# A change to a kernel

A Trainium2 kernel in raw Bass. Each change is traced through the code before it is run; then its result is given, and at the end why.

## The inputs

From the reference program:

~~~python
kernel_name = 'mk_decoder_preln_d2_seqx_r8_a4a921'
~~~

The reference program's inputs, by name, type and shape:

~~~text
x: float32 [4, 256, 128]
ctx_1024: float32 [4, 256, 128]
mask_BxS_ik0: int32 [4, 256]
L0_attn_Wq: float32 [128, 128]
L0_attn_bq: float32 [128]
L0_attn_Wk: float32 [128, 128]
L0_attn_bk: float32 [128]
L0_attn_Wv: float32 [128, 128]
L0_attn_bv: float32 [128]
L0_attn_Wo: float32 [128, 128]
L0_attn_bo: float32 [128]
L0_attn_proj: float32 [32, 8]
L0_xattn_wq: float32 [128, 128]
L0_xattn_bq: float32 [128]
L0_xattn_wk: float32 [128, 128]
L0_xattn_bk: float32 [128]
L0_xattn_wv: float32 [128, 128]
L0_xattn_bv: float32 [128]
L0_xattn_wo: float32 [128, 128]
L0_xattn_bo: float32 [128]
L0_ffn_q_nw: float32 [255, 128]
L0_ffn_q_nb: float32 [255]
L0_ffn_q_w1: float32 [256, 128, 16]
L0_ffn_q_b1: float32 [256, 16]
L0_ffn_q_w2: float32 [256, 16, 128]
L0_ffn_q_b2: float32 [256, 128]
L0_ffn_k_nw: float32 [255, 128]
L0_ffn_k_nb: float32 [255]
L0_ffn_k_w1: float32 [256, 128, 16]
L0_ffn_k_b1: float32 [256, 16]
L0_ffn_k_w2: float32 [256, 16, 128]
L0_ffn_k_b2: float32 [256, 128]
L0_ffn_v_nw: float32 [255, 128]
L0_ffn_v_nb: float32 [255]
L0_ffn_v_w1: float32 [256, 128, 16]
L0_ffn_v_b1: float32 [256, 16]
L0_ffn_v_w2: float32 [256, 16, 128]
L0_ffn_v_b2: float32 [256, 128]
L0_ffn_f_nw: float32 [255, 128]
L0_ffn_f_nb: float32 [255]
L0_ffn_f_w1: float32 [256, 128, 16]
L0_ffn_f_b1: float32 [256, 16]
L0_ffn_f_w2: float32 [256, 16, 128]
L0_ffn_f_b2: float32 [256, 128]
L1_attn_Wq: float32 [128, 128]
L1_attn_Wk: float32 [128, 128]
L1_attn_Wv: float32 [128, 128]
L1_attn_Wo: float32 [128, 128]
L1_xattn_Wq: float32 [128, 128]
L1_xattn_Wk: float32 [128, 128]
L1_xattn_Wv: float32 [128, 128]
L1_xattn_Wo: float32 [128, 128]
L1_xattn_bo: float32 [128]
L1_ffn_gamma: float32 [128]
L1_ffn_wq: float32 [1024, 128]
L1_ffn_keys: float32 [8, 32, 2, 64]
L1_ffn_table_down: float32 [8192, 128]
L1_ffn_table_up: float32 [8192, 128]
~~~

## The kernel

This version passes the check below. Parts that the changes do not touch are left out, as marked.

~~~python
import concourse.bass as bass
from concourse import mybir
from contextlib import ExitStack
B, S, E, H = 4, 256, 128, 16
D = E // H
P = 128
SUB = S // P
T = B * SUB
M = 4 * D
HG = P // M
DEPTH = 8
LEAVES = 2 ** DEPTH
# ... lines 13 to 26 left out
ROWS = P // D
BIG = 1.0e30
VW = 32
def decoder_program(nc, x_in, ctx_in, mask_in, attn_w, attn_bias, proj_t, node_w, node_b,
                    tab1_q, tab1_k, tab1_v, tab1_f, tab2_q, tab2_k, tab2_v, tab2_f,
                    gamma_in, peer_wq, peer_keys, table_down, table_up, out):
    f32, bf16 = mybir.dt.float32, mybir.dt.bfloat16
    i32, u32 = mybir.dt.int32, mybir.dt.uint32
    ALU = mybir.AluOpType
    ACT = mybir.ActivationFunctionType
    AX = mybir.AxisListType
    RMAX = bass.bass_isa.ReduceOp.max
    stack = ExitStack()
    with stack:
        def sb(name, shape, dt=f32):
            return stack.enter_context(nc.sbuf_tensor(name, shape, dt))
        def sem(name):
            return stack.enter_context(nc.semaphore(name))
        BANK = 512
        psum = stack.enter_context(nc.psum_tensor("psum", [P, 8 * BANK], f32))
        def bank(k, a=0, b=BANK):
            return psum[:, k * BANK + a:k * BANK + b]
# ... lines 49 to 54 stand in the diff
        keys_sb = sb("keys_sb", [P, 8, 2 * PK])
        down_sb = sb("down_sb", [P, EXPERTS])
        up_sb = sb("up_sb", [P, EXPERTS // P, P])
        maskrow = sb("maskrow", [P, B * S])
        identf = sb("identf", [P, P])
        identb = sb("identb", [P, P], bf16)
        ones = sb("ones", [3, S], bf16)
        zeros = sb("zeros", [P, 4 * S], bf16)
        head16 = sb("head16", [P, H])
        half16 = sb("half16", [P, H])
        projb = sb("projb", [P, M])
        feat_w = sb("feat_w", [P, H, M])
        blockm = sb("blockm", [P, HG, D + 1])
        causal_q = sb("causal_q", [P, P], bf16)
        causal_k = sb("causal_k", [P, P], bf16)
        halves = sb("halves", [P, 2, T])
        even_ids = sb("even_ids", [P, LEAVES // 2])
# ... lines 72 to 81 left out
        qk_f = [sb(f"qk_f{i}", [P, 2, S]) for i in range(2)]
        resid_f = sb("resid_f", [P, 2, S])
        parts = [sb(f"parts{i}", [P, 3, 2, S], bf16) for i in range(2)]
        vaug = [sb(f"vaug{i}", [P, SUB, H, VW]) for i in range(4)]
        rowmax = [sb(f"rowmax{i}", [P, SUB, H]) for i in range(2)]
        negmax = sb("negmax", [P, SUB, H])
        remax = sb("remax", [P, SUB, H])
        mparts = [sb(f"mparts{i}", [P, SUB, 3, H], bf16) for i in range(2)]
        mt = [sb(f"mt{i}", [3 * H, S], bf16) for i in range(2)]
        o_sb = arena3[:, 2048:3072].rearrange("p (g n) -> p g n", n=S)
        rsum = sb("rsum", [P, SUB, H])
        o_n = sb("o_n", [P, SUB, P])
        o_t = sb("o_t", [P, S])
        o_rf = [o_t[:, :], o_n[:, :, :].rearrange("p s e -> p (s e)")]
        arena = sb("arena", [P, 17408])
        aw = arena[:, :].bitcast(bf16)
        probs = ([arena3[:, i * 512:(i + 1) * 512] for i in range(HG)]
                 + [arena[:, 12288 + i * 512:12800 + i * 512] for i in range(HG)])
        STK = H * 2 * S
# ... lines 101 to 106 stand in the diff
        leaf2 = [arena[:, i:i + ROW2] for i in (ROW2, 4 * ROW2 + 2 * ROW1, 3 * ROW2 + 2 * ROW1, 2 * ROW2 + ROW1, 0)]
        zk = arena[:, 12288:16384].rearrange("p (t c) -> p t c", t=T)
        qf_t = arena2[:, 0:4096].rearrange("p (t g n) -> p t g n", t=T, g=HG)
        zq = arena3[:, 0:1024]
        eq = arena3[:, 1024:2048]
        kf = [k.rearrange("p (s c) -> p s c", s=SUB) for k in (arena3[:, 2048:3072], arena[:, 16384:17408])]
        sq = sb("sq", [P, 2, S])
        ctx_m = [sb(f"ctx_m{i}", [P, 2, HG, M]) for i in range(2)]
        picked2 = sb("picked2", [P, EXPERTS])
        mask_i = picked2[:, :].bitcast(i32)
        stab = sb("stab", [P, 2, H])
        kmax = sb("kmax", [P, T])
        kmax1 = sb("kmax1", [P, 1])
        kmaxg = sb("kmaxg", [P, 1])
        nkmax = sb("nkmax", [P, 1])
        fx = sb("fx", [P, T, P])
        ctx_rows = fx[:, :, :]
# ... lines 124 to 143 left out
        sim = arena[:, 2048:6144].rearrange("p (t g k) -> p t g k", t=T, g=2 * PH)
        hg = arena[:, 6144:14336].rearrange("p (c n) -> p c n", c=8)
        grid = [arena[:, 14336 + i * 1024:15360 + i * 1024] for i in range(3)]
# ... lines 147 to 159 left out
        in_x, in_w, in_ctx = sem("in_x"), sem("in_w"), sem("in_ctx")
# ... lines 161 to 165 left out
        xt_ps, xt_ready = sem("xt_ps"), sem("xt_ready")
        qk_ps, qk_ready, v_ps, v_ready = sem("qk_ps"), sem("qk_ready"), sem("v_ps"), sem("v_ready")
        part0_ready, part1_ready, parts_ready = sem("part0_ready"), sem("part1_ready"), sem("parts_ready")
        stk_ready = [sem(f"stk_ready{i}") for i in range(3)]
        max_in = [sem(f"max_in{i}") for i in range(3)]
        clear_ready = [sem(f"clear_ready{i}") for i in range(3)]
        pad_ready = [sem(f"pad_ready{i}") for i in range(3)]
        rows_ps, rows_max = sem("rows_ps"), sem("rows_max")
        mparts_ready, mt_ps, mt_ready = sem("mparts_ready"), sem("mt_ps"), sem("mt_ready")
        cols_ps, probs_ready, pv_ps = sem("cols_ps"), sem("probs_ready"), sem("pv_ps")
        o_ready, ot_ps, ot_ready = sem("o_ready"), sem("ot_ps"), sem("ot_ready")
        y_ps, x_ready = sem("y_ps"), sem("x_ready")
        ddq_ps, hn_ps = sem("ddq_ps"), sem("hn_ps")
        sq_ready, dd_ps, zq_ready, zk_ready = sem("sq_ready"), sem("dd_ps"), sem("zq_ready"), sem("zk_ready")
        eq_ready, qft_ps, qft_ready = sem("eq_ready"), sem("qft_ps"), sem("qft_ready")
        kmax_ready, kmax_all, nkmax_ready = sem("kmax_ready"), sem("kmax_all"), sem("nkmax_ready")
        ke_ready, kf_ready, cx_ps, cx_ready = sem("ke_ready"), sem("kf_ready"), sem("cx_ps"), sem("cx_ready")
# ... lines 183 to 188 stand in the diff
        dec_ready, idx_ready, leaf_done = sem("dec_ready"), sem("idx_ready"), sem("leaf_done")
        rows1_in = [sem(f"rows1_in{i}") for i in range(RING1)]
        rows2_in = [sem(f"rows2_in{i}") for i in range(RING2)]
        scaled, leaf_kept, leaf_added = sem("scaled"), sem("leaf_kept"), sem("leaf_added")
        fs_ps, fmax_ready = sem("fs_ps"), sem("fmax_ready")
        att_ready, at_ps, at_ready, fy_ps, fy_ready = (sem("att_ready"), sem("at_ps"), sem("at_ready"),
                                                       sem("fy_ps"), sem("fy_ready"))
        fyt_ps, fyt_ready, lgf_ps, decf_ready, idxf_ready = (sem("fyt_ps"), sem("fyt_ready"), sem("lgf_ps"),
                                                             sem("decf_ready"), sem("idxf_ready"))
        fh_ready, fg_ready = sem("fh_ready"), sem("fg_ready")
        pv2, pp2, px_ready, pxt_ps, pxt_ready = (sem("pv2"), sem("pp2"), sem("px_ready"), sem("pxt_ps"),
                                                 sem("pxt_ready"))
        wt_ps, wt_ready, wf_ps, wf_ready = sem("wt_ps"), sem("wt_ready"), sem("wf_ps"), sem("wf_ready")
        unit_ps, unit_ready, sim_ps, sim_ready = sem("unit_ps"), sem("unit_ready"), sem("sim_ps"), sem("sim_ready")
        grid_ready, e_ready, picked_ready, mix_ps = sem("grid_ready"), sem("e_ready"), sem("picked_ready"), sem("mix_ps")
        tdif_ready, texp_ready, trec_ready, diag_ready = (sem("tdif_ready"), sem("texp_ready"), sem("trec_ready"),
                                                          sem("diag_ready"))
# ... lines 206 to 214 left out
        def stage(n):
            return n // B
# ... lines 217 to 223 left out
        def split_bias(engine, link, a, b):
            p, src, w = bias_p[:, a:b], bias_sb[:, a:b], bias_w[:, a:b]
            link(engine.tensor_copy(w, src))
            link(engine.tensor_scalar(p, w, identf[0:3, 0:1], None, ALU.mult))
            for j in (1, 2):
                link(engine.tensor_tensor(src, src, w, ALU.subtract))
                link(engine.tensor_copy(w, src))
                if j == 2:
                    link(engine.tensor_scalar(w, w, identf[0:3, 2:3], None, ALU.mult))
                else:
                    link(engine.scalar_tensor_tensor(out=p, in0=w, scalar=identf[0:3, 1:2], in1=p,
                                                     op0=ALU.mult, op1=ALU.add))
            link(engine.tensor_tensor(p, p, w, ALU.add))
# ... lines 237 to 259 left out
        def finish_sp(sp):
            out_t = out.rearrange("b (s p) e -> p (b s) e", p=P)
            for t in range(T):
                sp.wait_ge(tile_ready, t + 1)
                sp.dma_start(out_t[:, t, :], x[:, t, :]).then_inc(out_done, 16)
            sp.wait_ge(out_done, 16 * T)
# ... lines 266 to 276 left out
        VECTOR_AT = {("route", 1): 1, ("norm", 1): 4, ("route", 2): 10, ("weigh", 0): 10, ("attend", 0): 11,
                     ("route", 3): 16, ("weigh", 1): 17, ("route_f", 0): 17, ("attend", 1): 20, ("route_f", 1): 23,
                     ("weigh", 2): 24, ("attend", 2): 25, ("route_f", 2): 25, ("weigh", 3): 27, ("attend", 3): 28,
                     ("route_f", 3): 29, ("next", NEXT[0]): 29, ("moments", NEXT[1]): 31, ("scale", NEXT[1]): 32,
# ... lines 281 to 283 left out
                for step, at in spots.items():
                    if at == g:
                        yield step
                if g < len(ORDER):
                    yield "leaf", g
        def last_tree(g):
            return ORDER[g][2] == 3
        def leaves_upto(g, last):
            return len([i for i in range(g + 1) if last_tree(i) == last])
        UNITS = 2 * B
        def unit_bank(u):
            return psum[:, (4 + u % 2 * 2) * BANK:(6 + u % 2 * 2) * BANK]
        def px_of(b):
            return px_t[b // 2][:, b % 2 * S:(b % 2 + 1) * S]
        TABS1, TABS2 = [tab1_q, tab1_k, tab1_v, tab1_f], [tab2_q, tab2_k, tab2_v, tab2_f]
        block = stack.enter_context(nc.Block())
        @block.sync
# ... lines 301 to 306 stand in the diff
            sp.dma_start(mask_i, mask_in.rearrange("b s -> (b s)").partition_broadcast(P)).then_inc(in_ctx, 16)
            sp.dma_start(w_sb[:, 4:16, :], attn_w[4:16].rearrange("a i o -> i a o")).then_inc(in_ctx, 16)
            sp.dma_start(nodes_sb[:, :, :], node_w).then_inc(in_tab, 16)
            sp.dma_start(nbias_sb, node_b.partition_broadcast(3)).then_inc(in_tab, 16)
            sp.dma_start(gamma_sb[:, :], gamma_in.partition_broadcast(P)).then_inc(in_keys, 16)
            sp.dma_start(wq_sb[:, :], peer_wq).then_inc(in_keys, 16)
            sp.dma_start(down_sb[:, :], table_down).then_inc(in_keys, 16)
            sp.dma_start(up_sb[:, :, :], table_up.rearrange("(c p) e -> p c e", p=P)).then_inc(in_keys, 16)
            sp.wait_ge(zeros_done, 2)
            for side in range(2):
                for h in range(PH):
                    r, c = (h % 2) * PD, side * 4 + h // 2
                    sp.dma_start(keys_sb[r:r + PD, c, (h % 2) * PK:(h % 2 + 1) * PK],
                                 peer_keys[side, h]).then_inc(in_keys, 16)
            def place(n):
                if n - 3 >= B:
                    sp.wait_ge(cols_ps, (n - 3 - B + 1) * H)
                if n - run_of(n)[0] < 3:
                    sp.wait_ge(clear_ready[n % 3], 1 if n < 2 * B else 2)
                sp.dma_start(max_rows[n % 3][:, :, 0, :],
                             zeros[0:3, 0:S].unsqueeze(1).to_broadcast([3, H, S])).then_inc(stk_ready[n % 3], 16)
                for part, ready in enumerate((part0_ready, part1_ready, parts_ready)):
                    sp.wait_ge(ready, n - B + 1)
                    for r, term in enumerate(TERMS):
                        for w in range(2):
                            if term[w] == part:
                                sp.dma_start(stk[n % 3][r:P:ROWS, :, w, :],
                                             parts[n % 2][:, part, w, :]).then_inc(stk_ready[n % 3], 16)
            def place_max(n):
                sp.wait_ge(mt_ready, n - B + 1)
                sp.dma_start(max_rows[n % 3][:, :, 0, :], mt[n % 2][:, :]).then_inc(max_in[n % 3], 16)
            def fixed(n):
                sp.wait_ge(clear_ready[n % 3], 1 if n < 2 * B else 2)
                sp.dma_start(max_rows[n % 3][:, :, 1, :],
                             ones[:, :].unsqueeze(1).to_broadcast([3, H, S])).then_inc(pad_ready[n % 3], 16)
            def run(first, last):
                if first == B:
                    sp.wait_ge(consts, 1)
                    sp.wait_ge(ctxt_ready, 2)
                    sp.wait_ge(mask_ready, 1)
                    sp.wait_ge(bias_ready, 2)
# ... lines 348 to 360 left out
            finish_sp(sp)
        @block.gpsimd
        def _(pool):
# ... lines 364 to 366 left out
            link(nc.gpsimd.memset(identf[:, :], 0.0))
            link(nc.gpsimd.affine_select(out=identf[:, :], in_=identf[:, :], compare_op=ALU.not_equal, fill=1.0,
                                         base=0, pattern=[[-1, P]], channel_multiplier=1))
            link(nc.gpsimd.tensor_copy(identb[:, :], identf[:, :]))
            link(nc.gpsimd.memset(ones[:, :], 1.0))
# ... lines 372 to 374 left out
            for j in range(D):
# ... lines 376 to 378 left out
            link(nc.gpsimd.affine_select(out=blockm[:, :, :], in_=blockm[:, :, :], compare_op=ALU.is_ge, fill=0.0,
                                         base=0, pattern=[[-M, HG], [0, D + 1]], channel_multiplier=1))
            link(nc.gpsimd.affine_select(out=blockm[:, :, :], in_=blockm[:, :, :], compare_op=ALU.is_ge, fill=0.0,
                                         base=M - 1, pattern=[[M, HG], [0, D + 1]], channel_multiplier=-1))
# ... lines 383 to 386 left out
            def squares(n):
                pool.wait_ge(qk_ready, n + 1)
                if n >= 1:
                    pool.wait_ge(hn_ps, n)
                nc.gpsimd.tensor_tensor(sq[:, :, :], qk_f[n % 2][:, :, :], qk_f[n % 2][:, :, :], ALU.mult).then_inc(sq_ready, 1)
            def split(n):
                q = qk_f[n % 2][:, :, :]
                p = parts[n % 2]
                pool.wait_ge(qk_ready, n + 1)
                if n - 2 >= B:
                    pool.wait_ge(stk_ready[(n - 2) % 3], 16 * 13 * placed(n - 2))
                if stage(n) == 1:
                    b = batch(n)
                    link(nc.gpsimd.tensor_tensor(qk_f[n % 2][:, 0, :], qk_f[n % 2][:, 0, :],
# ... lines 401 to 418 left out
            def clear(i):
                nc.gpsimd.memset(arena[:, i * (STK // 2):(i + 1) * (STK // 2)], 0.0).then_inc(clear_ready[i], 1)
# ... lines 421 to 515 left out
            pool.wait_ge(bias_ready, 2)
# ... lines 517 to 521 left out
            p = bias_p[:, 9 * P:NB]
            for j in range(3):
                row = identf[0:3, j:j + 1].to_broadcast([3, 4 * NODES])
# ... lines 525 to 530 left out
            nc.gpsimd.tensor_copy(nbias_w[:, 0:1], p[:, 0:1]).then_inc(nbias_ready, 1)
            ffn()
            run(*RUNS[1])
            peer()
        @block.scalar
        def _(act):
            link = chain(act, act_step)
            def copy(o, i, s):
                nc.scalar.activation(o, i, ACT.Copy).then_inc(s, 1)
            def evac_x(n):
                act.wait_ge(xt_ps, n + 1)
                if n >= 2:
                    act.wait_ge(v_ps, n - 1)
                copy(xn_t[n % 2][:, :], bank(4, 0, S), xt_ready)
            def evac_qk(n):
                act.wait_ge(qk_ps, n + 1)
                if n >= B + 2:
# ... lines 548 to 556 stand in the diff
                if n >= 4:
                    if n - 4 < B:
                        act.wait_ge(cx_ps, n - 3)
                    else:
                        act.wait_ge(pv_ps, B + (n - 3 - B) * H)
                copy(vaug[n % 4][:, :, :, 0:D],
                     bank(4, S, 2 * S).rearrange("p (s h d) -> p s h d", s=SUB, h=H), v_ready)
            def evac_qkv(n):
                evac_qk(n)
                evac_v(n)
            def evac_ot(n):
                act.wait_ge(ot_ps, n - B + 1)
                act.wait_ge(y_ps, n)
                copy(o_t[:, :], bank(tail_bank(n), 0, S), ot_ready)
            def evac_o(n):
                act.wait_ge(pv_ps, B + (n - B + 1) * H)
                if n > B:
                    act.wait_ge(or_ps, n - B)
                copy(o_sb[:, :, :], psum[:, 6 * BANK:8 * BANK].rearrange("p (g n) -> p g n", n=S), osb_ready)
            def evac_mt(n):
                act.wait_ge(mt_ps, n - B + 1)
                if n - 2 >= B:
                    act.wait_ge(max_in[(n - 2) % 3], 16 * placed(n - 2))
                copy(mt[n % 2][:, :], mt_bank, mt_ready)
            def exps(n, h):
                act.wait_ge(cols_ps, (n - B) * H + h + 1)
                k = (n - B) * H + h
                if k >= 2 * HG and k % HG == 0:
# ... lines 585 to 590 stand in the diff
                if n + 1 < B:
                    evac_x(n + 1)
                    evac_qkv(n + 1)
                else:
                    act.wait_ge(wt_ps, 1)
                    copy(wq_sb[:, 0:BANK], bank(4), wt_ready)
                    copy(wq_sb[:, BANK:2 * BANK], bank(5), wt_ready)
                act.wait_ge(zq_ready, n + 1)
                if n >= 1:
                    act.wait_ge(qft_ps, SUB * n)
                nc.scalar.activation(eq, zq, ACT.Exp).then_inc(eq_ready, 1)
                for s in range(SUB):
                    act.wait_ge(qft_ps, SUB * n + s + 1)
                    nc.scalar.activation(qf_t[:, SUB * n + s, :, :], bank(6).rearrange("p (g n) -> p g n", g=HG),
                                         ACT.Copy, bias=1e-4).then_inc(qft_ready, 1)
            act.wait_ge(nkmax_ready, 1)
            for n in range(B):
                if n == 2:
                    act.wait_ge(wf_ps, 1)
                    copy(fold_w, bank(5), wf_ready)
                    for half in range(2):
                        act.wait_ge(ctxt_ps, half + 1)
                        copy(ctx_t[:, half * BANK:(half + 1) * BANK], bank(2 + 4 * half), ctxt_ready)
                if n >= 2:
                    act.wait_ge(cx_ps, n - 1)
                nc.scalar.activation(kf[n % 2], zk[:, SUB * n:SUB * n + SUB, :], ACT.Exp,
                                     bias=nkmax[:, 0:1]).then_inc(ke_ready, 1)
# ... lines 618 to 651 left out
            def evac_fx(b):
                act.wait_ge(fxt_ps, b + 1)
                copy(fx_t[:, :], bank(4 if b else 3, 0, S), fxt_ready)
            def evac_px(i):
                act.wait_ge(pxt_ps, i + 1)
                copy(px_t[i], bank(3), pxt_ready)
            def evac_sims(t):
                act.wait_ge(sim_ps, t + 1)
                copy(sim[:, t, :, :], bank(t % 2).rearrange("p (g k) -> p g k", k=PK), sim_ready)
# ... lines 661 to 665 left out
            def ffn():
                def keep(g):
                    b, s, f = ORDER[g]
                    act.wait_ge(leaf_done, g + 1)
                    copy(fval[b % 2][:, s, :] if f == 2 else fqk_t[b % 2][:, f, s * P:s * P + P],
                         bank(6 + g % 2, 0, P), leaf_kept)
                kept = 0
                for what, i in steps(SCALAR_AT):
# ... lines 674 to 678 left out
                    elif what == "leaf":
# ... lines 680 to 684 left out
                        for l in range(LW):
# ... lines 686 to 690 left out
                            a = nc.scalar.activation(w, w, ACT.Copy, scale=hact[i % 2][:, l:l + 1])
                            if l % 4 == 3:
                                a.then_inc(scaled, 1)
                    elif what == "weigh":
                        act.wait_ge(fmax_ready, i + 1)
                        for s in range(SUB):
                            nc.scalar.activation(att[:, s, :], bank(5, s * S, s * S + S), ACT.Exp, bias=fneg[:, s:s + 1],
                                                 scale=float(E) ** -0.5, accum_out=fsum[:, s:s + 1]).then_inc(att_ready, 1)
                    elif what == "mix":
                        act.wait_ge(at_ps, i + 1)
                        copy(att_t[:, :, :], bank(5).rearrange("p (c n) -> p c n", c=4), at_ready)
                    elif what == "turn_f":
                        act.wait_ge(fyt_ps, i + 1)
                        copy(fy_t[:, :], bank(4, 0, S), fyt_ready)
            def peer():
# ... lines 706 to 716 left out
                def diagonals(t, a, b):
# ... lines 718 to 720 left out
                    for h in range(a, b):
                        i = nc.scalar.activation(diag[t % 2][:, h, :], identf[:, :], ACT.Copy,
                                                 scale=trec[t % 2][:, h:h + 1])
                    i.then_inc(diag_ready, 1)
                top_exp(0)
                for t in range(T):
                    for h in range(PH):
# ... lines 728 to 731 left out
                        nc.scalar.activation(psum[:, (4 + 2 * (k % 2)) * BANK:(6 + 2 * (k % 2)) * BANK], grid[k % 3],
                                             ACT.Exp, bias=tneg[:, t, h:h + 1]).then_inc(e_ready, 1)
# ... lines 734 to 747 left out
        def _(dve):
            link = chain(dve, dve_step)
            def moments_of(n):
# ... lines 751 to 753 left out
                elif stage(n) == 2:
# ... lines 755 to 782 left out
            def onorm(n):
# ... lines 784 to 786 left out
                for s in range(SUB):
                    o4 = bank(5 - s).rearrange("p (h c) -> p h c", c=VW)
                    link(nc.vector.reciprocal(rsum[:, s, :].unsqueeze(2), o4[:, :, D:D + 1]))
                    i = nc.vector.tensor_tensor(o_n[:, s, :].rearrange("p (h d) -> p h d", d=D), o4[:, :, 0:D],
                                                rsum[:, s, :].unsqueeze(2).to_broadcast([P, H, D]), ALU.mult)
# ... lines 792 to 798 left out
            def row_max(n, h):
                k = (n - B) * H + h
                dve.wait_ge(rows_ps, k + 1)
                if stage(n) == 2:
# ... lines 803 to 805 left out
                    i = nc.vector.tensor_reduce(rowmax[n % 2][:, :, h], bank(k % 2).rearrange("p (s n) -> p s n", s=SUB),
                                                AX.X, ALU.max)
                i.then_inc(rows_max, 1)
            def max_parts(n):
                dve.wait_ge(rows_max, (n - B + 1) * H)
                if n - 2 >= B:
                    dve.wait_ge(mt_ps, n - 1 - B)
                mp = mparts[n % 2]
                link(nc.vector.tensor_scalar(negmax[:, :, :], rowmax[n % 2][:, :, :], -1.0, None, ALU.mult))
                link(nc.vector.tensor_copy(mp[:, :, 0, :], negmax[:, :, :]))
                link(nc.vector.tensor_tensor(remax[:, :, :], negmax[:, :, :], mp[:, :, 0, :], ALU.subtract))
                link(nc.vector.tensor_copy(mp[:, :, 1, :], remax[:, :, :]))
                nc.vector.tensor_tensor(mp[:, :, 2, :], remax[:, :, :], mp[:, :, 1, :], ALU.subtract).then_inc(mparts_ready, 1)
                dve.wait_ge(mparts_ready, n - B + 1)
            for i in range(4):
                link(nc.vector.memset(vaug[i][:, :, :, :], 0.0))
                i = nc.vector.memset(vaug[i][:, :, :, D:D + 1], 1.0)
# ... lines 823 to 831 stand in the diff
                if n + 1 < B:
                    norm(n + 1)
                dve.wait_ge(ddq_ps, n + 1)
                if n >= 1:
                    dve.wait_ge(eq_ready, n)
                ddq = psum[:, 0:2 * BANK].rearrange("p (g m) -> p g m", m=M)
                ddk = psum[:, 2 * BANK:4 * BANK].rearrange("p (g m) -> p g m", m=M)
                half_norm = bank(7, 0, 64).rearrange("p (w s h) -> p w (s h)", w=2, s=SUB)
                sv = stab[:, :, :].rearrange("p s h -> p (s h)")
                link(nc.vector.tensor_reduce(sv, ddq, AX.X, ALU.max))
                dve.wait_ge(hn_ps, n + 1)
                link(nc.vector.tensor_tensor(sv, half_norm[:, 0, :], sv, ALU.add))
                nc.vector.tensor_tensor(zq.rearrange("p (g m) -> p g m", m=M), ddq,
                                        sv.unsqueeze(2).to_broadcast([P, 2 * H, M]), ALU.subtract).then_inc(zq_ready, 1)
                dve.wait_ge(dd_ps, n + 1)
                nc.vector.tensor_reduce(kmax[:, SUB * n:SUB * n + SUB],
                                        psum[:, 2 * BANK:4 * BANK].rearrange("p (s c) -> p s c", s=SUB), AX.X, ALU.max)
                dve.wait_ge(zq_ready, n + 1)
                link(nc.vector.tensor_copy(sv, half_norm[:, 1, :]))
# ... lines 851 to 859 stand in the diff
            nc.vector.tensor_scalar(maskrow[:, :], mask_i, 0.0, None, ALU.not_equal).then_inc(mask_ready, 1)
            dve.wait_ge(kmax_all, 1)
            nc.vector.tensor_scalar(nkmax[:, :], kmaxg[:, :], -1.0, None, ALU.mult).then_inc(nkmax_ready, 1)
            def key_features(n):
                dve.wait_ge(ke_ready, n + 1)
                nc.vector.tensor_scalar(kf[n % 2], kf[n % 2], 1e-4, None, ALU.add).then_inc(kf_ready, 1)
            def own_blocks(n):
                dve.wait_ge(cx_ps, n + 1)
                if n >= 2:
                    dve.wait_ge(pv_ps, n - 1)
                c4 = context_bank(n).rearrange("p (g h c) -> p g h c", g=HG, c=D + 1)
                own = blockm[:, :, 0:D].unsqueeze(1).to_broadcast([P, HG, HG, D])
                for side, src in enumerate((c4[:, :, :, 0:D], c4[:, :, :, D:D + 1].to_broadcast([P, HG, HG, D]))):
                    i = nc.vector.tensor_tensor(ctx_m[n % 2][:, side, :, :].rearrange("p g (h d) -> p g h d", d=D),
                                                src, own, ALU.mult)
                i.then_inc(cx_ready, 1)
            key_features(0)
# ... lines 877 to 916 left out
            def moments(src, a, b):
                for t in range(a, b):
                    i = nc.vector.bn_stats(fstats[:, t, :], src[:, t, :])
# ... lines 920 to 923 left out
            def scale(src, r, a, b):
                for t in range(a, b):
                    i = nc.vector.tensor_scalar(fx[:, t, :], src[:, t, :], fmean[:, t, 0:1], r[:, t:t + 1],
                                                ALU.subtract, ALU.mult)
                return i
            def ffn_norm(part, a, b):
# ... lines 930 to 932 left out
                link(scale(x, fpow[1], a, b))
                moments(fx, a, b)
                nc.vector.tensor_scalar(fpow[0][:, a:b], fmean[:, a:b, 1], float(E) / (E - 1), None,
# ... lines 936 to 939 left out
                scale(fx, fpow[3], a, b).then_inc(fx_ready, 1)
# ... lines 941 to 959 left out
            def hidden(g):
                b, s, f = ORDER[g]
                src = fy[b][:, s, :] if f == 3 else fx[:, SUB * b + s, :]
# ... lines 963 to 966 left out
                for l in range(LW):
                    w = r[:, l * E:(l + 1) * E]
                    i = nc.vector.tensor_tensor_reduce(w, w, src, 1.0, r[:, LW * E + l:LW * E + l + 1], ALU.mult, ALU.add,
# ... lines 970 to 976 left out
            def score_max(b):
                dve.wait_ge(fs_ps, b + 1)
                link(nc.vector.tensor_reduce(frow[:, :], bank(5).rearrange("p (s n) -> p s n", s=SUB), AX.X, ALU.max))
                nc.vector.tensor_scalar(fneg[:, :], frow[:, :], -float(E) ** -0.5, None, ALU.mult).then_inc(fmax_ready, 1)
# ... lines 981 to 990 left out
            def ffn():
                for what, i in steps(VECTOR_AT):
# ... lines 993 to 1000 left out
                    elif what == "scale":
# ... lines 1002 to 1016 left out
            def peer_norm(part, a, b):
# ... lines 1018 to 1021 left out
                link(scale(x, fpow[1], a, b))
# ... lines 1023 to 1026 left out
                nc.vector.tensor_scalar(q, q, float(E), None, ALU.mult).then_inc(pv2, 1)
# ... lines 1028 to 1030 left out
                link(nc.vector.tensor_scalar(n, n, float(E) ** 0.5, None, ALU.mult))
# ... lines 1032 to 1036 left out
            def best8(out, src, n):
                for g in range(n):
                    i = nc.vector.max(out[g], src[g])
# ... lines 1040 to 1101 left out
                            elif h == 1:
                                choose(t + 1, 2)
                        if t >= 1 and h == 2:
                            mix(t - 1)
                        if t + 2 < T and h in (3, 4):
                            candidates(t + 2, h - 3)
                        if t >= 1 and h == 5:
                            add(t - 1)
                        if t + 1 < T and h == 5:
                            weight_sum(t + 1)
                mix(T - 1)
                add(T - 1)
            run(*RUNS[0])
            ffn()
            run(*RUNS[1])
            peer()
        @block.tensor
# ... lines 1119 to 1133 stand in the diff
                if n >= 1:
                    pe.wait_ge(v_ready, n)
                if n == B:
                    pe.wait_ge(wf_ready, 1)
                if tails_ahead(n):
                    pe.wait_ge(ot_ready, tails_ahead(n))
                for s in range(SUB):
                    i = nc.tensor.transpose(bank(4, s * P, s * P + P), xn[n % 3][:, s, :], identf[:, :])
                i.then_inc(xt_ps, 1)
            def kv_of(n):
                return ctx_t[:, batch(n) * S:(batch(n) + 1) * S] if stage(n) in (1, 3) else xn_t[n % 2][:, :]
            def pre_qk(n):
                a = stage(n)
                pe.wait_ge(xt_ready, n + 1)
                if n >= 1:
                    pe.wait_ge(qk_ready, n)
                if tails_ahead(n):
                    pe.wait_ge(x_ready, tails_ahead(n))
# ... lines 1152 to 1164 stand in the diff
                pre_qk(n)
                pre_v(n)
            def turn_out(n):
                pe.wait_ge(osb_ready, n - B + 1)
                pe.wait_ge(x_ready, n)
                pe.wait_ge(v_ready, pres_ahead(n))
                pe.wait_ge(mt_ready, min(n + 2, run_of(n)[1] + 1) - B)
                pe.wait_ge(qk_ready, min(n + 4, run_of(n)[1] + 1))
                for s in range(SUB):
                    for g in range(H // 4):
                        i = nc.tensor.transpose(bank(5 - s, g * P, g * P + P), o_sb[:, g, s * P:s * P + P], identf[:, :])
                i.then_inc(or_ps, 1)
            def tail_a(n):
                pe.wait_ge(o_ready, n - B + 1)
                for s in range(SUB):
                    i = nc.tensor.transpose(bank(tail_bank(n), s * P, s * P + P), o_n[:, s, :], identf[:, :])
                i.then_inc(ot_ps, 1)
            def tail_b(n):
                pe.wait_ge(ot_ready, n + 1)
                if n >= 1:
                    pe.wait_ge(x_ready, n)
# ... lines 1186 to 1192 stand in the diff
            def score_rows(n, h):
                k = (n - B) * H + h
                if h == 0:
                    pe.wait_ge(stk_ready[n % 3], 16 * 13 * placed(n))
                if k >= 2:
                    pe.wait_ge(rows_max, k - 1)
                if h == 0 and n - run_of(n)[0] < 3:
                    pe.wait_ge(pad_ready[n % 3], 16 * (1 if n < 2 * B else 2))
                q, kk = stk[n % 3][:, h, 0, :], stk[n % 3][:, h, 1, :]
                o, causal = bank(k % 2), stage(n) == 2
                if causal:
                    nc.tensor.matmul(diagonal_of(k % 2), identb[:, :], causal_q[:, :].unsqueeze(1).to_broadcast([P, 2, P]),
                                     start=True, stop=False, skip_group_check=True)
                for s in range(SUB):
                    keys = P if causal and s == 0 else S
                    r = P if causal and s else s * S
                    i = nc.tensor.matmul(o[:, r:r + keys], q[:, s * P:s * P + P], kk[:, 0:keys], start=not causal, stop=True,
                                         skip_group_check=causal)
                i.then_inc(rows_ps, 1)
            def score_cols(n, h):
# ... lines 1213 to 1218 left out
                causal = stage(n) == 2
# ... lines 1220 to 1227 left out
            def values(n, g):
# ... lines 1229 to 1234 left out
                for c in range(SUB):
                    q0 = P if stage(n) == 2 and c else 0
                    for j in range(HG):
                        o = psum[32 * j:32 * j + VW, 6 * BANK + g * S + q0:6 * BANK + g * S + S]
                        i = nc.tensor.matmul(o, vaug[n % 4][:, c, g * HG + j, :],
                                             probs[(k + j) % (2 * HG)][:, c * S:c * S + S - q0],
                                             start=(c == 0), stop=(c == SUB - 1))
                        if c == SUB - 1:
                            i.then_inc(pv_ps, 1)
            def max_turn(n):
                pe.wait_ge(mparts_ready, n - B + 1)
                first, last = run_of(n)
                pe.wait_ge(qk_ready, min(n + 2, last + 1))
                pe.wait_ge(x_ready, max(n - 1, first))
                for s in range(SUB):
                    i = nc.tensor.transpose(mt_bank[:, s * P:s * P + P],
# ... lines 1251 to 1260 stand in the diff
                    pe.wait_ge(feat_ready, 1)
                if n >= 1:
                    pe.wait_ge(zk_ready if w else zq_ready, n)
                pe.wait_ge(qk_ready, n + 1)
                fw = feat_w[:, :, :].rearrange("p h m -> p (h m)")
                for s in range(SUB):
                    i = nc.tensor.matmul(bank(2 * w + s), qk_f[n % 2][:, w, s * P:s * P + P], fw, start=True, stop=True)
                i.then_inc(dd_ps if w else ddq_ps, 1)
            def half_norms(n):
                pe.wait_ge(sq_ready, n + 1)
                if n >= 1:
                    pe.wait_ge(zk_ready, n)
                for w in range(2):
                    for s in range(SUB):
                        j = (w * SUB + s) * H
                        i = nc.tensor.matmul(bank(7, j, j + H), sq[:, w, s * P:s * P + P], half16[:, :], start=True, stop=True)
                i.then_inc(hn_ps, 1)
            def turn_q(n, s):
# ... lines 1279 to 1281 left out
                for g in range(HG):
                    j = (s * HG + g) * P
                    i = nc.tensor.transpose(bank(6, g * P, g * P + P), eq[:, j:j + P], identf[:, :])
                i.then_inc(qft_ps, 1)
            def fold_turn():
                pe.wait_ge(in_keys, 320)
                pe.wait_ge(v_ready, B)
                pe.wait_ge(qk_ready, B)
                for c in range(8):
                    i = nc.tensor.transpose(bank(4 + c // 4, c % 4 * P, c % 4 * P + P), wq_sb[:, c * P:(c + 1) * P], identf[:, :])
# ... lines 1292 to 1316 left out
            def keys_values(n):
# ... lines 1318 to 1324 left out
                for g in range(HG):
                    for s in range(SUB):
                        i = nc.tensor.matmul(context_bank(n)[:, g * 36:g * 36 + 36], kf[n % 2][:, s, g * P:g * P + P],
                                             vaug[n % 4][:, s, g * HG:g * HG + HG, 0:D + 1],
# ... lines 1329 to 1333 left out
            for t in range(T):
                j = (2 + 4 * (t // 4)) * BANK + t % 4 * P
                i = nc.tensor.transpose(psum[:, j:j + P], ctx_rows[:, t, :], identf[:, :])
# ... lines 1337 to 1352 left out
            for n in range(B):
# ... lines 1354 to 1358 left out
                if n == 2:
                    pe.wait_ge(bias_ready, 2)
# ... lines 1361 to 1363 left out
            def run(first, last):
# ... lines 1365 to 1370 left out
                pre_qk(first + 2)
                for n in range(first, last + 1):
                    for h in range(H):
# ... lines 1374 to 1376 left out
                        for what, m in pres_at(n, h, last):
                            if what == "x":
                                pre_x(m)
                            elif what == "qk":
                                pre_qk(m)
# ... lines 1382 to 1414 left out
            def logits(s, f, src, o):
                o = o[:, 0:NODES]
                nc.tensor.matmul(o, src[:, s * P:s * P + P], nodes_sb[:, f, :], start=True, stop=False)
                n0 = 9 * P + f * NODES
                return nc.tensor.matmul(o, ones[0:3, 0:P], bias_of(n0, n0 + NODES), start=False, stop=True)
            def turn_fx(b):
# ... lines 1421 to 1423 left out
                for s in range(SUB):
                    j = (4 if b else 3) * BANK + s * P
                    i = nc.tensor.transpose(psum[:, j:j + P], fx[:, SUB * b + s, :], identf[:, :])
# ... lines 1427 to 1438 left out
            def ffn():
                pe.wait_ge(ot_ready, 2 * B)
                def leaf(g):
# ... lines 1442 to 1447 left out
                    for l in range(LW + 1):
# ... lines 1449 to 1451 left out
                        ab = (w, identf[:, :]) if f < 2 else (identf[:, :], w)
                        i = nc.tensor.matmul(o, *ab, start=(l == 0), stop=(l == LW and f < 3))
                    if f == 3:
                        i = nc.tensor.matmul(o, identf[:, :], fy[b][:, s, :], start=False, stop=True)
                    i.then_inc(leaf_done, 1)
                for what, b in steps(TENSOR_AT):
# ... lines 1458 to 1473 left out
                    elif what == "mix":
                        pe.wait_ge(att_ready, SUB * (b + 1))
                        for s in range(SUB):
                            for c in range(SUB):
                                j = (s * SUB + c) * P
                                i = nc.tensor.transpose(bank(5, j, j + P), att[:, s, c * P:c * P + P], identf[:, :])
# ... lines 1480 to 1488 left out
                    elif what == "turn_f":
# ... lines 1490 to 1492 left out
                        for s in range(SUB):
                            i = nc.tensor.transpose(bank(4, s * P, s * P + P), fy[b][:, s, :], identf[:, :])
# ... lines 1495 to 1499 left out
            def turn_px(i):
                pe.wait_ge(px_ready, i + 1)
                for t in range(2 * SUB):
                    j = 3 * BANK + t * P
                    j = nc.tensor.transpose(psum[:, j:j + P], fx[:, 2 * SUB * i + t, :], identf[:, :])
# ... lines 1505 to 1563 left out
def kernel(**a):
# ... lines 1565 to 1568 left out
    def by_width(w):
        return w.reshape(w.shape[:-1] + (H, D)).swapaxes(-1, -2).reshape(w.shape)
# ... lines 1571 to 1577 left out
    bias = [by_width(a["L0_attn_bq"]), by_width(a["L0_attn_bk"]), a["L0_attn_bv"], a["L0_attn_bo"],
# ... lines 1579 to 1586 left out
    ins = {
        "x_in": a["x"], "ctx_in": a["ctx_1024"], "mask_in": a["mask_BxS_ik0"],
        "attn_w": np.stack(ws), "attn_bias": np.concatenate(bias),
# ... lines 1590 to 1608 left out
~~~

## The check

Each version is built for the chip and then run in the instruction-level simulator with its race detector on. The run must end, and the outputs must be finite and agree with the reference within bounds. A version can fail by a data race, a semaphore race, a deadlock, NaN or inf, wrong values, a read of memory that it has not written, or a refusal by the build. The simulator fills memory that was never written with NaN and refuses most reads of bytes that still belong to an earlier tile. The race detector takes semaphore waits and drains, with what follows from them, as order. Queue order serves between TensorE's matmuls and transposes, except in the row-tile case below; on another engine it does not order a compute instruction's write after an earlier compute instruction's read, whatever the distance. It also counts as data races, when nothing orders them, two engines on one PSUM bank and 32-partition quadrant, reads included; two matmuls from different row tiles of one tiling mode into one bank and quadrant; and two Pool instructions in which different Q7 cores both read or both write the same 16 partitions, the cores being counted from each operand's start partition. A wait on an engine's compute instruction covers its earlier compute instructions. Most reads of SBUF or PSUM bytes last written under another tensor's name are refused, padding included.

## Change 1, to the kernel above

~~~diff
--- before.py
+++ after.py
@@ -49,6 +49,7 @@
         w_sb = sb("w_sb", [P, 16, P])
         NB = 9 * P + 4 * NODES
         bias_p = sb("bias_p", [3, NB], bf16)
+        bias_c = sb("bias_c", [P, 6])
         nodes_sb = sb("nodes_sb", [P, 4, NODES])
         gamma_sb = sb("gamma_sb", [P, P])
         wq_sb = sb("wq_sb", [P, 2 * PH * PD])
@@ -101,6 +102,7 @@
         stk = [aw[:, i * STK:(i + 1) * STK].rearrange("p (h w n) -> p h w n", h=H, w=2)
                for i in range(3)]
         max_rows = [i[NT:NT + 2 * ROWS + 1:ROWS] for i in stk]
+        bias_r = arena[0:9, 2048:2048 + P]
         bias_sb, bias_w = arena[0:3, 0:9 * P], arena[0:3, 9 * P:9 * P + 9 * P // 2].bitcast(bf16)
         nbias_sb, nbias_w = arena2[0:3, 4096:5116], sb("nbias_w", [3, 4 * NODES], bf16)[:, :]
         leaf1 = [arena[:, i:i + ROW1] for i in (2 * ROW2, 5 * ROW2 + 2 * ROW1, 3 * ROW2 + ROW1)]
@@ -183,6 +185,7 @@
         dve_step, act_step, pool_step = sem("dve_step"), sem("act_step"), sem("pool_step")
         out_done = sem("out_done")
         nbias_ready = sem("nbias_ready")
+        bias_ps, columns_ready = sem("bias_ps"), sem("columns_ready")
         bias_ready, osb_ready, or_ps = sem("bias_ready"), sem("osb_ready"), sem("or_ps")
         fv, fp, fx_ready, fxt_ps, fxt_ready, lg_ps = (sem("fv"), sem("fp"), sem("fx_ready"), sem("fxt_ps"),
                                                       sem("fxt_ready"), sem("lg_ps"))
@@ -301,6 +304,7 @@
         def _(sp):
             sp.dma_start(x[:, :, :], x_in.rearrange("b (s p) e -> p (b s) e", p=P)).then_inc(in_x, 16)
             sp.dma_start(w_sb[:, 0:4, :], attn_w[0:4].rearrange("a i o -> i a o")).then_inc(in_w, 16)
+            sp.dma_start(bias_r, attn_bias.rearrange("(a p) -> a p", p=P)).then_inc(in_w, 16)
             sp.dma_start(bias_sb, attn_bias.partition_broadcast(3)).then_inc(in_w, 16)
             sp.dma_start(projb[:, :], proj_t).then_inc(in_w, 16)
             sp.dma_start(ctx_rows, ctx_in.rearrange("b (s p) e -> p (b s) e", p=P)).then_inc(in_ctx, 16)
@@ -548,9 +552,15 @@
                     act.wait_ge(parts_ready, n - B - 1)
                 elif n >= 2:
                     act.wait_ge(dd_ps, min(n - 1, B))
-                scale = float(D) ** -0.25 if stage(n) == 0 else 1.0
-                nc.scalar.activation(qk_f[n % 2][:, :, :], bank(5).rearrange("p (w n) -> p w n", w=2),
-                                     ACT.Copy, scale=scale).then_inc(qk_ready, 1)
+                if stage(n) < 2:
+                    act.wait_ge(columns_ready, 1)
+                    for w in range(2):
+                        i = nc.scalar.activation(qk_f[n % 2][:, w, :], bank(5, w * S, w * S + S), ACT.Identity,
+                                                 bias=bias_c[:, 4 * stage(n) + w:4 * stage(n) + w + 1],
+                                                 scale=float(D) ** -0.25 if stage(n) == 0 else 1.0)
+                    i.then_inc(qk_ready, 1)
+                else:
+                    copy(qk_f[n % 2][:, :, :], bank(5).rearrange("p (w n) -> p w n", w=2), qk_ready)
             def evac_v(n):
                 act.wait_ge(v_ps, n + 1)
                 act.wait_ge(vaug_clear, 1)
@@ -585,6 +595,9 @@
                     act.wait_ge(pv_ps, B + k - HG)
                 w = SUB * S - P if stage(n) == 2 else SUB * S
                 nc.scalar.activation(probs[k % (2 * HG)][:, 0:w], bank(2 + k % 2, 0, w), ACT.Exp, scale=float(D) ** -0.5).then_inc(probs_ready, 1)
+            act.wait_ge(bias_ps, 1)
+            nc.scalar.activation(bias_c[:, 0:2], bank(6, 0, 2), ACT.Copy, scale=float(D) ** -0.25)
+            copy(bias_c[:, 4:6], bank(6, 4, 6), columns_ready)
             evac_x(0)
             evac_qkv(0)
             for n in range(B):
@@ -823,9 +836,9 @@
             i.then_inc(vaug_clear, 1)
             norm(0)
             dve.wait_ge(consts, 1)
-            dve.wait_ge(in_w, 48)
-            split_bias(nc.vector, link, 0, 4 * P)
-            nc.vector.tensor_copy(bias_w[:, 0:1], bias_p[:, 0:1]).then_inc(bias_ready, 1)
+            dve.wait_ge(in_w, 64)
+            split_bias(nc.vector, link, 2 * P, 4 * P)
+            nc.vector.tensor_copy(bias_w[:, 0:1], bias_p[:, 2 * P:2 * P + 1]).then_inc(bias_ready, 1)
             nc.vector.tensor_tensor(feat_w[:, :, :], head16[:, :].unsqueeze(2).to_broadcast([P, H, M]),
                                     projb[:, :].unsqueeze(1).to_broadcast([P, H, M]), ALU.mult).then_inc(feat_ready, 1)
             for n in range(B):
@@ -851,9 +864,9 @@
                 nc.vector.tensor_tensor(zk[:, SUB * n:SUB * n + SUB, :].rearrange("p s (g m) -> p (s g) m", m=M), ddk,
                                         sv.unsqueeze(2).to_broadcast([P, 2 * H, M]), ALU.subtract).then_inc(zk_ready, 1)
                 dve.wait_ge(zk_ready, n + 1)
-                if n < B - 1:
+                if 0 < n < B - 1:
                     split_bias(nc.vector, link, (4 + 2 * n) * P, min(6 + 2 * n, 9) * P)
-            nc.vector.tensor_copy(bias_w[:, 0:1], bias_p[:, 0:1]).then_inc(bias_ready, 1)
+            nc.vector.tensor_copy(bias_w[:, 0:1], bias_p[:, 2 * P:2 * P + 1]).then_inc(bias_ready, 1)
             link(nc.vector.tensor_reduce(kmax1[:, :], kmax[:, :], AX.X, ALU.max))
             nc.vector.tensor_copy(kmax1[:, :], kmax1[:, :]).then_inc(kmax_ready, 1)
             dve.wait_ge(in_ctx, 48)
@@ -1119,15 +1132,13 @@
         def _(pe):
             def bias_of(a, b):
                 return bias_p[0:3, a:b]
-            BIAS = {(0, 0): 0, (0, 1): 1, (0, 2): 2, (0, 3): 3, (1, 0): 4, (1, 1): 5, (1, 2): 6, (1, 3): 7, (3, 3): 8}
-            def project(o, lhs, rhs, key, by_row):
+            BIAS = {(0, 2): 2, (0, 3): 3, (1, 2): 6, (1, 3): 7, (3, 3): 8}
+            def project(o, lhs, rhs, key):
                 r = BIAS.get(key)
                 i = nc.tensor.matmul(o, lhs, rhs, start=True, stop=r is None)
                 if r is None:
                     return i
                 bias = bias_of(r * P, r * P + P)
-                if by_row:
-                    return nc.tensor.matmul(o, bias, ones[0:3, :], start=False, stop=True)
                 return nc.tensor.matmul(o, ones[0:3, 0:P], bias, start=False, stop=True)
             def pre_x(n):
                 pe.wait_ge(xn_ready, n + 1)
@@ -1152,13 +1163,13 @@
                 if n >= B and turns_ahead(n) > 0:
                     pe.wait_ge(mt_ready, turns_ahead(n))
                 for w, src in ((0, xn_t[n % 2][:, :]), (1, kv_of(n))):
-                    i = project(bank(5, w * S, w * S + S), w_sb[:, 4 * a + w, :], src, (a, w), True)
+                    i = project(bank(5, w * S, w * S + S), w_sb[:, 4 * a + w, :], src, (a, w))
                 i.then_inc(qk_ps, 1)
             def pre_v(n):
                 a, kv = stage(n), kv_of(n)
                 for s in range(SUB):
                     i = project(bank(4, S + s * P, S + s * P + P), kv[:, s * P:s * P + P], w_sb[:, 4 * a + 2, :],
-                                (a, 2), False)
+                                (a, 2))
                 i.then_inc(v_ps, 1)
             def pre(n):
                 pre_x(n)
@@ -1186,7 +1197,7 @@
                 o = o_rf[n % 2] if n < B else o_t
                 for s in range(SUB):
                     i = project(bank(tail_bank(n) + 1, s * P, s * P + P), o[:, s * P:s * P + P], w_sb[:, 4 * stage(n) + 3, :],
-                                (stage(n), 3), False)
+                                (stage(n), 3))
                 i.then_inc(y_ps, 1)
             def diagonal_of(k):
                 return bank(k).rearrange("p (a n) -> p a n", n=P)[:, 0:3:2, :]
@@ -1251,10 +1262,11 @@
                                             mparts[n % 2][:, s, :, :].rearrange("p a h -> p (a h)"), identb[:, :])
                 i.then_inc(mt_ps, 1)
             pe.wait_ge(consts, 1)
-            pe.wait_ge(in_w, 48)
+            pe.wait_ge(in_w, 64)
+            nc.tensor.transpose(bank(6, 0, 9), bias_r, identf[0:9, 0:9]).then_inc(bias_ps, 1)
             pre_x(0)
+            pre_qk(0)
             pe.wait_ge(bias_ready, 1)
-            pre_qk(0)
             pre_v(0)
             def features(n, w):
                 if n == 0 and w == 0:
~~~

### Trace

1. The hunks, in order.
 - New SBUF tensor `bias_c` [P, 6] f32.
 - New view `bias_r = arena[0:9, 2048:2176]`.
 - New semaphores `bias_ps` and `columns_ready`.
 - A fourth DMA on `in_w`, filling `bias_r`.
 - `evac_qk`: two Identity activations with a per-partition bias for stages 0 and 1, one copy for stages 2 and 3.
 - The ACT prologue: two copies from bank 6 into `bias_c`.
 - DVE: the `in_w` wait becomes 64, the first split shrinks to `2 * P, 4 * P`, the split at n=0 is dropped, and the dummy copy reads column 2P.
 - PE: `BIAS` loses the keys for w=0 and w=1, and `project` loses `by_row` (three callers edited).
 - PE prologue: `in_w` 64, a transpose into bank 6, and `pre_qk(0)` moved ahead of the `bias_ready` wait.

2. `in_w` count. The printed increments are `w_sb[:, 0:4]`, `bias_r`, `bias_sb` and `projb`, so 4 × 16 = 64. The old three gave 48, which matches the old waits. Both printed waits become `wait_ge(in_w, 64)`, the full total, so no partial sum from several DMAs can satisfy them. Lines left out might hold another `in_w` wait; none is printed.

3. The DMA itself. `attn_bias` fills `arena[0:3, 0:9 * P]` by broadcast, so it has 1152 elements, and `"(a p) -> a p"` with p=128 gives [9, 128], the shape of `bias_r`. The partition comes from dim 0 and the last dim is contiguous. Does it overlap other early data? `bias_sb` is columns 0 to 1152 and `bias_w` is 1152 to 1728; `bias_r` starts at 2048. `zk` starts at 12288 and the second `kf` at 16384. There is no overlap with these, and the in-place subtractions on `bias_sb` leave `bias_r` alone.

4. Who overwrites `bias_r`? STK = 16·2·256 = 8192 bf16, so `clear(0)` covers arena 0 to 4096, including 2048 to 2176. Its call sits in left-out lines. The same range already holds `bias_sb` and `bias_w`, which DVE uses until the second `bias_ready`, so the passing kernel must clear after that. Does that point cover the new PE read? Before the second `bias_ready`, DVE waits `ddq_ps` and `dd_ps` for n=0 to 3. Those increments are on matmuls that follow the transpose on PE, and a wait covers earlier PE instructions. The SP stack placements also follow `bias_ready` 2. The read precedes the clear.

5. The transpose. `nc.tensor.transpose(bank(6, 0, 9), bias_r, identf[0:9, 0:9])` computes in.T @ identity: K = 9, M = 128, N = 9, so the output is [128, 9], as named. All dtypes are f32, so the two-byte pairing problem that the Trainium skill's PSUM page gives for 1- and 2-byte transposes does not arise with the odd count of 9. `identf` is Pool's, behind `wait_ge(consts, 1)`; `bias_r` is behind `in_w` 64. Both operands start at partition 0. Column a of bank 6 holds `attn_bias[a*128 + p]`.

6. Bank 6 sharing. ACT reads it after `act.wait_ge(bias_ps, 1)`. Could PE write bank 6 again while ACT reads? Later writers include `turn_q`, the context transposes (j = 6·BANK for t ≥ 4) and `values`. All come after `pre_qk(0)`, which holds `pe.wait_ge(xt_ready, n + 1)`. `xt_ready` 1 comes from `evac_x(0)`, queued on ACT after both `bias_c` copies, and a wait on it covers them. Meanwhile `pre_x(0)` writes bank 4 only. No same-bank meeting remains.

7. `bias_c` contents and its read. The first activation writes columns 0:2 scaled by D^-0.25; the second writes 4:6 unscaled and raises `columns_ready`. Is the first one covered without its own increment? `act.wait_ge(columns_ready, 1)` waits on the later ACT instruction, which covers the earlier. Such an order is needed: the Trainium skill's VectorE page reports a ScalarE accumulator result read stale as the next operation's scale. Reads are `4 * stage(n) + w`: n=0..3 gives 0, 1; n=4..7 gives 4, 5. Columns 2 and 3 are neither written nor read.

8. Arithmetic. The old result was (q + b)·s. The new one is `func(scale * in + bias)` = s·q + s·b for stage 0, and q + b with scale 1 for stage 1. The output channel is bank 5's partition, because the weight is the stationary operand, so a per-partition bias is the right axis; `by_width` already permutes q and k. Stages 2 and 3 had no q/k entry in old `BIAS` and used scale 1, as the copy now does. `bias_c` is not rounded to bf16.

9. Legality of the activation. The bias is a [128, 1] f32 SBUF pointer, input in PSUM, output f32 in SBUF. The Trainium skill's ScalarE page allows pointer biases and lists identity as a function, with such cheap functions in every set. Out and in are both [128, 256].

10. Two instructions where one was. The increment sits only on w=1. Consumers waiting on `qk_ready` are covered for w=0, since the wait on an engine's compute instruction covers its earlier compute instructions. The buffer-reuse waits `parts_ready` and `dd_ps` stand before both. `pre_qk(n)` waits `qk_ready` n before rewriting bank 5, so the w=0 read cannot be overtaken.

11. Remaining row biases. Needed keys are 2, 3, 6, 7, 8. The first split makes columns 2P to 4P; n=1 makes 6P to 8P; n=2 makes 8P to min(10, 9)P = 9P; n=0 and n=3 make none. Every key left in `BIAS` is covered and the unwritten columns 0–2P and 4P–6P have no printed reader. The dummy copy reads column 2P, written in the first split; column 0 would now be unwritten. The second write of `bias_w[:, 0:1]` follows the linked splits of n=1 and n=2.

12. Does the moved `bias_ready` wait cause a cycle or early read? `pre_qk(0)` reads `w_sb`, `xn_t[0]` and no `bias_p`. With `r is None` each matmul has start and stop true; the w=1 start clears bank 5's bits only after w=0 is finished. `pre_v(0)` still follows `bias_ready` 1. ACT's chain is `bias_ps`, `xt_ps`, `qk_ps`, `v_ps`, in PE's own order. DVE reaches `bias_ready` through `norm(0)`, `consts` and `in_w`, none dependent on ACT's new work. There is no cycle.

13. Space: 24 bytes per partition and two semaphores; the totals cannot be formed from the printed lines.

14. No fault emerges. The riskiest new access is ACT's read of bank 6 against later PE writes there, closed by `pe.wait_ge(xt_ready, n + 1)` in `pre_qk(0)`; next is the reuse of `bias_r` by `clear(0)`, closed through `ddq_ps` and `bias_ready`. The unseen `clear(0)` call and any unseen `in_w` wait leave a small remainder. The forecast is a pass.

Verdict before the run: it passes the check (chance of passing: 88 in 100).

### Result

The version passed the check. It also gave the right result on a Trainium2 chip.

## Why change 1 passed

A near version read memory that it had not written, or went out of bounds:

~~~text
RuntimeError: Attempt to read data for sbuf tensor bias_p (id: 7) accessed memory that's uninitialized
~~~

From that version to this one:

~~~diff
--- before.py
+++ after.py
@@ -839,5 +839,5 @@
             dve.wait_ge(in_w, 64)
             split_bias(nc.vector, link, 2 * P, 4 * P)
-            nc.vector.tensor_copy(bias_w[:, 0:1], bias_p[:, 0:1]).then_inc(bias_ready, 1)
+            nc.vector.tensor_copy(bias_w[:, 0:1], bias_p[:, 2 * P:2 * P + 1]).then_inc(bias_ready, 1)
             nc.vector.tensor_tensor(feat_w[:, :, :], head16[:, :].unsqueeze(2).to_broadcast([P, H, M]),
                                     projb[:, :].unsqueeze(1).to_broadcast([P, H, M]), ALU.mult).then_inc(feat_ready, 1)
@@ -867,5 +867,5 @@
                 if 0 < n < B - 1:
                     split_bias(nc.vector, link, (4 + 2 * n) * P, min(6 + 2 * n, 9) * P)
-            nc.vector.tensor_copy(bias_w[:, 0:1], bias_p[:, 0:1]).then_inc(bias_ready, 1)
+            nc.vector.tensor_copy(bias_w[:, 0:1], bias_p[:, 2 * P:2 * P + 1]).then_inc(bias_ready, 1)
             link(nc.vector.tensor_reduce(kmax1[:, :], kmax[:, :], AX.X, ALU.max))
             nc.vector.tensor_copy(kmax1[:, :], kmax1[:, :]).then_inc(kmax_ready, 1)
~~~

After the change only the values 2, 3, 6, 7 and 8 remain in `BIAS`. The splits build `bias_p` for exactly these: `2 * P` to `4 * P` first, `6 * P` to `8 * P` at n=1 and `8 * P` to `9 * P` at n=2. Columns 0 to `2 * P` and `4 * P` to `6 * P` lose their writer.

The easiest place to break was the small `tensor_copy` that only carries `bias_ready`. The near version kept `bias_p[:, 0:1]` in both copies, and the message names `bias_p` as uninitialized. It does not say which copy. Likely the first, since it comes earlier on that queue and column 0 has no writer in the printed code. `bias_p[:, 2 * P:2 * P + 1]` lies in the first split, so both copies read written bytes. The check's rule against reading unwritten memory decides it.

The new path holds too. `bias_r` is behind `in_w` 64. `columns_ready` comes from the later of the two copies into `bias_c` and covers both. PE cannot rewrite bank 6 early, because `pre_qk(0)` waits on `xt_ready`, raised by `evac_x(0)` after those copies. The pass on the chip agrees.

The trace in hindsight. Step 11 decided the near fault: it matched the surviving keys with the split ranges and saw that "column 0 would now be unwritten". Step 6 closed the bank 6 reuse and step 7 the two writes of `bias_c`. Step 4 rested partly on left-out lines for the call of `clear(0)`, and step 2 for any further wait on `in_w`; the pass shows no fault from either in the simulator. Step 13 left the space total unformed; the build accepted it.

To carry over. When a change stops producing part of a buffer, list every remaining reader of that part, including copies whose value is unused and which exist only to raise a semaphore.
